# Prologue schedule rework: start-up step order, pairing of score-maximum steps with projection jobs, and the issue queue of the first K stack load

A Trainium2 kernel in raw Bass, reviewed for correctness before it was run.

## The reference

~~~python
import numpy as np
import jax
import jax.numpy as jnp
def _softmax(x, axis=-1):
    return jax.nn.softmax(x, axis=axis)
def _gelu(x):
    return jax.nn.gelu(x, approximate=True)
def _silu(x):
    return jax.nn.silu(x)
def _sigmoid(x):
    return jax.nn.sigmoid(x)
def _layernorm(x, axis=-1, eps=1e-05):
    m = jnp.mean(x, axis=axis, keepdims=True)
    v = jnp.var(x, axis=axis, keepdims=True)
    return (x - m) / jnp.sqrt(v + eps)
def _scatter_add(tgt, idx, src, axis=0):
    return tgt.at[idx].add(src)
def _segment_sum(src, seg, n):
    return jax.ops.segment_sum(src, seg, n)
kernel_name = 'mk_xattn_ffn_d1_seqx_r4_ca4cc9'
def setup_inputs(seed: int=0):
    np.random.seed(seed)
    _w = jnp.asarray
    def _rec_inputs():
        import jax
        import jax.numpy as jnp
        _rk = jax.random.key(seed)
        x = -0.0002928 + 1 * jax.random.normal(jax.random.fold_in(_rk, 1), (2, 512, 256), jnp.float32)
        _lenS = 512 - jax.random.randint(jax.random.fold_in(_rk, 7), (2,), 0, max(1, 512 // 4) + 1, jnp.int32)
        _lenS2 = 1024 - jax.random.randint(jax.random.fold_in(_rk, 8), (2,), 0, max(1, 1024 // 4) + 1, jnp.int32)
        _ctx_1024P = jax.random.normal(jax.random.fold_in(_rk, 11), (2, 16, 256), jnp.float32)
        _ctx_1024c = jax.random.dirichlet(jax.random.fold_in(_rk, 511), 0.3 * jnp.ones((16,), jnp.float32), (2, 1024))
        _ctx_1024t = jnp.einsum('bsk,bkd->bsd', _ctx_1024c, _ctx_1024P)
        _ctx_1024t = _ctx_1024t * jax.lax.rsqrt(jnp.mean(jnp.square(_ctx_1024t)) + 1e-12) * 0.953939
        ctx_1024 = -1.39393e-06 + 0.999914 * (_ctx_1024t + 0.3 * jax.random.normal(jax.random.fold_in(_rk, 611), (2, 1024, 256), jnp.float32))
        return (x, ctx_1024)
    x, ctx_1024 = _rec_inputs()
    def _L0_xattn_setup():
        import jax, jax.numpy as jnp
        import numpy as np
        D_EMB = 256
        N_HEAD = 16
        D_K = D_EMB // N_HEAD
        def _heads(x):
            B, S, _ = x.shape
            return x.reshape(B, S, N_HEAD, D_K).transpose(0, 2, 1, 3)
        key = jax.random.key(seed)
        ks = jax.random.split(key, 11)
        B, S = (2, 512)
        s = 1.0 / np.sqrt(D_EMB)
        inp = {'Q': jax.random.normal(ks[0], (B, S, D_EMB), jnp.float32), 'K': jax.random.normal(ks[1], (B, S, D_EMB), jnp.float32), 'V': jax.random.normal(ks[2], (B, S, D_EMB), jnp.float32), 'W_Q': jax.random.normal(ks[3], (D_EMB, D_EMB), jnp.float32) * s, 'b_Q': jax.random.normal(ks[4], (D_EMB,), jnp.float32) * s, 'W_K': jax.random.normal(ks[5], (D_EMB, D_EMB), jnp.float32) * s, 'b_K': jax.random.normal(ks[6], (D_EMB,), jnp.float32) * s, 'W_V': jax.random.normal(ks[7], (D_EMB, D_EMB), jnp.float32) * s, 'b_V': jax.random.normal(ks[8], (D_EMB,), jnp.float32) * s, 'W_O': jax.random.normal(ks[9], (D_EMB, D_EMB), jnp.float32) * s, 'b_O': jax.random.normal(ks[10], (D_EMB,), jnp.float32) * s}
        return inp
    _L0_xattn_all = _L0_xattn_setup()
    _L0_xattn_in = {k: v for k, v in _L0_xattn_all.items() if k in ('W_Q', 'b_Q', 'W_K', 'b_K', 'W_V', 'b_V', 'W_O', 'b_O')}
    del _L0_xattn_all
    def _L0_ffn_setup():
        import jax, jax.numpy as jnp
        import numpy as np
        D_MODEL = 256
        H_SHARED = 512
        H_ROUTED = 256
        N_EXPERTS = 8
        TOP_K = 2
        key = jax.random.key(seed)
        ks = jax.random.split(key, 8)
        B, T = (2, 512)
        sc_d = 1.0 / np.sqrt(D_MODEL)
        sc_hs = 1.0 / np.sqrt(H_SHARED)
        sc_hr = 1.0 / np.sqrt(H_ROUTED)
        return {'x': jax.random.normal(ks[0], (B, T, D_MODEL), dtype=jnp.float32), 'router_w': jax.random.normal(ks[1], (N_EXPERTS, D_MODEL), dtype=jnp.float32) * sc_d, 'router_bias': jnp.zeros((N_EXPERTS,), dtype=jnp.float32), 'sw1': jax.random.normal(ks[2], (D_MODEL, H_SHARED), dtype=jnp.float32) * sc_d, 'sw3': jax.random.normal(ks[3], (D_MODEL, H_SHARED), dtype=jnp.float32) * sc_d, 'sw2': jax.random.normal(ks[4], (H_SHARED, D_MODEL), dtype=jnp.float32) * sc_hs, 'ew1': jax.random.normal(ks[5], (N_EXPERTS, D_MODEL, H_ROUTED), dtype=jnp.float32) * sc_d, 'ew2': jax.random.normal(ks[6], (N_EXPERTS, H_ROUTED, D_MODEL), dtype=jnp.float32) * sc_hr}
    _L0_ffn_all = _L0_ffn_setup()
    _L0_ffn_in = {k: v for k, v in _L0_ffn_all.items() if k in ('router_w', 'router_bias', 'sw1', 'sw3', 'sw2', 'ew1', 'ew2')}
    del _L0_ffn_all
    return {'x': x, 'ctx_1024': ctx_1024, 'L0_xattn_W_Q': _L0_xattn_in['W_Q'], 'L0_xattn_b_Q': _L0_xattn_in['b_Q'], 'L0_xattn_W_K': _L0_xattn_in['W_K'], 'L0_xattn_b_K': _L0_xattn_in['b_K'], 'L0_xattn_W_V': _L0_xattn_in['W_V'], 'L0_xattn_b_V': _L0_xattn_in['b_V'], 'L0_xattn_W_O': _L0_xattn_in['W_O'], 'L0_xattn_b_O': _L0_xattn_in['b_O'], 'L0_ffn_router_w': _L0_ffn_in['router_w'], 'L0_ffn_router_bias': _L0_ffn_in['router_bias'], 'L0_ffn_sw1': _L0_ffn_in['sw1'], 'L0_ffn_sw3': _L0_ffn_in['sw3'], 'L0_ffn_sw2': _L0_ffn_in['sw2'], 'L0_ffn_ew1': _L0_ffn_in['ew1'], 'L0_ffn_ew2': _L0_ffn_in['ew2']}
def reference(x, ctx_1024, L0_xattn_W_Q, L0_xattn_b_Q, L0_xattn_W_K, L0_xattn_b_K, L0_xattn_W_V, L0_xattn_b_V, L0_xattn_W_O, L0_xattn_b_O, L0_ffn_router_w, L0_ffn_router_bias, L0_ffn_sw1, L0_ffn_sw3, L0_ffn_sw2, L0_ffn_ew1, L0_ffn_ew2):
    import jax
    import jax.numpy as jnp
    def _L0_xattn_ref(Q, K, V, W_Q, b_Q, W_K, b_K, W_V, b_V, W_O, b_O):
        import jax, jax.numpy as jnp
        import numpy as np
        D_EMB = 256
        N_HEAD = 16
        D_K = D_EMB // N_HEAD
        def _heads(x):
            B, S, _ = x.shape
            return x.reshape(B, S, N_HEAD, D_K).transpose(0, 2, 1, 3)
        q = _heads(Q @ W_Q.T + b_Q)
        k = _heads(K @ W_K.T + b_K)
        v = _heads(V @ W_V.T + b_V)
        scale = 1.0 / jnp.sqrt(jnp.asarray(D_K, q.dtype))
        scores = jnp.einsum('bhqd,bhkd->bhqk', q, k) * scale
        probs = jax.nn.softmax(scores, axis=-1)
        attn = jnp.einsum('bhqk,bhkd->bhqd', probs, v)
        B, H, S, d = attn.shape
        attn = attn.transpose(0, 2, 1, 3).reshape(B, S, H * d)
        return attn @ W_O.T + b_O
    def _L0_ffn_ref(x, router_w, router_bias, sw1, sw3, sw2, ew1, ew2):
        import jax, jax.numpy as jnp
        import numpy as np
        D_MODEL = 256
        H_SHARED = 512
        H_ROUTED = 256
        N_EXPERTS = 8
        TOP_K = 2
        B, T, C = x.shape
        xf = x.reshape(-1, C)
        shared_out = jax.nn.silu(xf @ sw1) * (xf @ sw3) @ sw2
        s = jax.nn.sigmoid((xf @ router_w.T).astype(jnp.float32))
        sel_scores = s + router_bias.astype(jnp.float32)
        _, topk_idx = jax.lax.top_k(sel_scores, TOP_K)
        s_sel = jnp.take_along_axis(s, topk_idx, axis=1)
        denom = s_sel.sum(axis=1, keepdims=True)
        gates = jnp.where(denom > 1e-09, s_sel / (denom + 1e-09), 1.0 / TOP_K).astype(x.dtype)
        one_hot = jax.nn.one_hot(topk_idx, N_EXPERTS, dtype=x.dtype)
        comb = jnp.einsum('nke,nk->ne', one_hot, gates)
        h = jax.nn.gelu(jnp.einsum('nd,edh->neh', xf, ew1), approximate=False)
        y = jnp.einsum('neh,ehd->ned', h, ew2)
        routed_out = jnp.einsum('ned,ne->nd', y, comb)
        return (shared_out + routed_out).reshape(B, T, C)
    x = x + _L0_xattn_ref(_layernorm(x, axis=-1), ctx_1024, ctx_1024, L0_xattn_W_Q, L0_xattn_b_Q, L0_xattn_W_K, L0_xattn_b_K, L0_xattn_W_V, L0_xattn_b_V, L0_xattn_W_O, L0_xattn_b_O)
    x = x + _L0_ffn_ref(_layernorm(x, axis=-1), L0_ffn_router_w, L0_ffn_router_bias, L0_ffn_sw1, L0_ffn_sw3, L0_ffn_sw2, L0_ffn_ew1, L0_ffn_ew2)
    return x
_drawn_inputs = setup_inputs
def setup_inputs(seed=0):
    import zlib
    import numpy as np
    out = dict(_drawn_inputs(seed))
    spreads = {'L0_ffn_router_bias': (0.0, 0.1)}
    factors = {}
    for name, (base, spread) in spreads.items():
        noise = np.random.default_rng([zlib.crc32(name.encode()), seed]).standard_normal(out[name].shape)
        drawn = base * np.exp(spread * noise) if base else spread * noise
        out[name] = jnp.asarray(drawn.astype(out[name].dtype))
    for name, factor in factors.items():
        out[name] = (out[name] * factor).astype(out[name].dtype)
    return out
~~~

## The kernel before

This version passed the check below.

Parts that the change does not touch are left out, as marked.

~~~python
from contextlib import ExitStack
import concourse.bass as bass
from concourse import mybir
F32 = mybir.dt.float32
F32R = mybir.dt.float32r
BF16 = mybir.dt.bfloat16
ALU = mybir.AluOpType
ACT = mybir.ActivationFunctionType
AX = mybir.AxisListType
P = 128
B, S, T, D = 2, 512, 1024, 256
NH, DK = 16, 16
NE, HS = 8, 512
N = 512
KT = D // P
GH = 4
NG = B * NH // GH
HG = NH // GH
QT = S // P
KP = T // P // 2
UG = GH * KP
NU = NG * UG
LEAD = 22
TERMS = 6
KROWS = TERMS * DK
EPS = 1e-5
BF16_ONES = 1.0 + 2.0 ** -9 - 2.0 ** -16
SLOTS = 3
PR = 8
HR = 7
EW = 6
def xattn_ffn(nc, x, ctxT, wqT, wkT, wvT, woP, smalls, bias_rows, sw1, sw3, sw2, ew1, ew2, out):
    splits = [("w", 0), ("c", 0, 0), ("c", 0, 1), ("w", 1), ("w", 2), ("c", 1, 0), ("c", 1, 1)]
    jobs = [("T", 0, 0, 0), ("T", 0, 1, 0), ("K", 0, 0, 0), ("K", 0, 0, 1), ("Q", 0, 0, 0),
            ("K", 0, 1, 0), ("K", 0, 1, 1), ("Q", 0, 1, 0)] + [("V", 0, i, 0) for i in range(4)]
    jobs += [("T", 1, 0, 0), ("T", 1, 1, 0)]
    for m in range(2):
        jobs += [("K", 1, m, 0), ("K", 1, m, 1), ("Q", 1, m, 0)]
    jobs += [("V", 1, i, 0) for i in range(4)] + [("B", 0, 0, 0)]
    NJ = len(jobs)
    POOL_MID = 9
    kq_jobs = [j for j in jobs if j[0] in "KQ"]
    kq_of = {j: c for c, j in enumerate(kq_jobs)}
    def job_frees(i, upto):
        return sum(1 for n in range(upto) if n % 4 == i)
    def around_unit(n):
        todo = []
        m = n + LEAD
        if m < NU:
            todo += [("max", m)]
        g1 = (m - UG - 2) // UG
        if (m - UG - 2) % UG == 0 and 0 < g1 < NG:
            todo += [("negmax", g1)]
        if n % 2 == 1 and n >= 5:
            q = n // 4 - 1
            if q < NU // 4:
                todo += [("pv", q, (n % 4) // 2)]
        g, r = n // UG - 1, n % UG
        if 0 <= g < NG:
            if r == 3:
                todo += [("evac", g)]
            if r == 5:
                todo += [("recip", g)]
            if g < NG - 1:
                if r == 9:
                    todo += [("sums", g)]
                if r == 11:
                    todo += [("norm", g)]
                if r == 14 and g % HG == HG - 1:
                    todo += [("oproj", g // HG)]
        if n == 6 * UG + 1:
            todo += [("stats2", 0)]
        if n == 6 * UG + 4:
            todo += [("rstd2", 0)]
        if n == 6 * UG + 6:
            todo += [("norm2", 0)]
        if n == 6 * UG + 9:
            todo += [("xpose2", 0)]
        if n == 6 * UG + 13:
            todo += [("router", 0)]
        return todo
    steps = [("stats", 0), ("split", 0), ("rstd", 0), ("split", 1), ("norm1", 0), ("split", 2), ("split", 3)]
    steps += [("job", 0), ("job", 1), ("job", 2), ("mid", 0), ("mid", 1), ("split", 4), ("job", 3), ("mid", 2), ("job", 4)]
    steps += [("stats", 1), ("mid", 3), ("rstd", 1), ("job", 5), ("mid", 4), ("norm1", 1), ("job", 6)]
    steps += [("mid", 5), ("ones", 0), ("job", 7), ("split", 5), ("mid", 6), ("split", 6), ("mid", 7), ("ones", 1)]
    m = 0
    for n in range(8, NJ):
        steps.append(("job", n))
        if n == 13:
            steps.append(("wo",))
        if m < UG and n >= 11:
            steps.append(("max", m))
            m += 1
        if n > 8:
            steps.append(("mid", n - 1))
    steps += [("mid", NJ - 1), ("clear",), ("ones", 2)] + [("max", i) for i in range(m, UG)]
    steps += [("negmax", 0)] + [("max", m) for m in range(UG, LEAD)]
    for n in range(NU + 6):
        if n < NU:
            steps.append(("unit", n))
        steps += around_unit(n)
    pairs = [(tb, k) for tb in range(2) for k in range(4 + NE)]
    steps += [("h", 0), ("h", 1), ("sums", NG - 1), ("norm", NG - 1), ("h", 2), ("h", 3), ("oproj", 1)]
    for p in range(4, len(pairs)):
        tb, k = pairs[p]
        if p == 6:
            steps += [("stats2", 1), ("rstd2", 1), ("norm2", 1)]
        steps.append(("h", p))
        if p == 8:
            steps += [("xpose2", 1)]
        if p == 9:
            steps += [("router", 1)]
        if k == 4:
            steps.append(("y", tb * (NE + 1)))
        elif k > 4:
            steps.append(("y", tb * (NE + 1) + k - 4))
        elif k == 0:
            steps.append(("y", tb * (NE + 1) - 1))
    steps.append(("y", 2 * (NE + 1) - 1))
    ring_at = {}
    for st in steps:
        if st[0] in ("max", "negmax", "sums", "oproj", "xpose2", "router", "y"):
            ring_at[st] = len(ring_at)
    def y_of_entry(i):
        tb, k = i // (4 + 2 * NE), i % (4 + 2 * NE)
        return tb * (NE + 1) + (0 if k < 4 else 1 + (k - 4) // 2)
    def entry_of_pair(p):
        tb, k = pairs[p]
        return tb * (4 + 2 * NE) + (k if k < 4 else 4 + 2 * (k - 4))
    NSW = 6
    NCH = NSW + 2 * 2 * NE
    sw_src = [sw1[0:P, :], sw1[P:D, :], sw3[0:P, :], sw3[P:D, :],
              sw2[0:2 * P, :].rearrange("(k p) n -> p k n", p=P), sw2[2 * P:, :].rearrange("(k p) n -> p k n", p=P)]
    EARLY = NSW + EW
    def chunk_src(c):
        if c < NSW:
            return sw_src[c]
        q = (c - NSW) // 2 % NE
        return (ew1, ew2)[(c - NSW) % 2][q].rearrange("(k p) n -> p k n", p=P)
    with ExitStack() as ctx:
        def sb(name, shape, dt):
            return ctx.enter_context(nc.sbuf_tensor(name, shape, dt))
        def sem(name):
            return ctx.enter_context(nc.semaphore(name))
        psum = ctx.enter_context(nc.psum_tensor("psum", [P, 8, N], F32))
# ... lines 146 to 149 left out
        SWH = sb("SWH", [P, NSW, 1024], F32R)
        WH = sb("WH", [P, 10, N], F32R)
        XT = sb("XT", [P, 8, N], F32R)
        PB = sb("PB", [P, PR, 2 * N], F32)
        VA = sb("VA", [P, B, 8, NH, DK + 1], F32)
        QS = [sb(f"QS{i}", [P, GH, S], BF16) for i in range(SLOTS)]
        KS = [sb(f"KS{i}", [P, GH, T], BF16) for i in range(SLOTS)]
        RAW = sb("RAW", [P, 2, N], F32)
        TMP = sb("TMP", [P, 4, N], F32)
        PARTS = sb("PARTS", [P, 2, 3, N], BF16)
# ... lines 160 to 163 left out
        rw_raw = small[:, 4 + HG:].rearrange("p (k e) -> p k e", k=KT)
        rows = sb("rows", [P, D + NE], F32)
        bo_sb, rb_sb = rows[:, 0:D], rows[:, D:]
        rw = sb("rw", [P, 2, KT, NE], F32R)
        ident = sb("ident", [P, P], F32)
        identb = sb("identb", [P, P], BF16)
        sel = sb("sel", [P, P], F32)
        stats = sb("stats", [P, 8, 6], F32)
        mv = sb("mv", [P, 8, 2], F32)
        ve = sb("ve", [P, 8], F32)
# ... lines 174 to 176 left out
        nt2 = sb("nt2", [P, 8], F32)
        rstd = sb("rstd", [P, 8], F32)
        negm = sb("negm", [P, 2, GH, QT], F32)
        nhl = sb("nhl", [P, 2, QT, 2, GH], BF16)
# ... lines 181 to 184 left out
        rsum16 = sb("rsum16", [P, GH * N // P], F32)
        xn = KS[2][:, :, :].bitcast(F32).rearrange("p a b -> p (a b)").rearrange("p (t d) -> p t d", d=D)
        craw = PB[:, 0:4, :].rearrange("p a b -> p (a b)").rearrange("p (k t) -> p k t", k=KT)
        wraw = PB[:, 4:6, :].rearrange("p a b -> p (a b)").rearrange("p (w k n) -> p w k n", w=4, k=KT)
# ... lines 189 to 192 left out
        WK, WQ, WV = 0, 1, 2
# ... lines 194 to 196 left out
        U, RC, RU = TMP[:, 0, :], TMP[:, 1, :], TMP[:, 3, :]
# ... lines 198 to 203 left out
        qs_d = nc.dram_tensor("qs_d", (B, 2, 3, 2, DK, GH, S), BF16, kind="Internal").ap()
        ks_d = nc.dram_tensor("ks_d", (B, 2, 3, 2, DK, GH, T), BF16, kind="Internal").ap()
# ... lines 206 to 212 left out
        const_step = sem("const_step")
        ones = sem("ones")
        acc_zero = sem("acc_zero")
        var_ready = sem("var_ready")
# ... lines 217 to 230 left out
        kq_split = sem("kq_split")
        kq_stored = [sem(f"kq_stored{c}") for c in range(len(kq_jobs))]
        stk_loaded = [sem(f"stk_loaded{i}") for i in range(SLOTS)]
        bias_loaded = [sem(f"bias_loaded{i}") for i in range(2)]
        ring_full = sem("ring_full")
# ... lines 236 to 249 left out
        su_recip = sem("su_recip")
        ru_loaded = sem("ru_loaded")
        ru_zero = sem("ru_zero")
        rt_exp = sem("rt_exp")
        h_full = sem("h_full")
        h_free = [sem(f"h_free{i}") for i in range(2)]
        g_ready = sem("g_ready")
        ht_ready = sem("ht_ready")
        stored = sem("stored")
        block = ctx.enter_context(nc.Block())
        def ring_bank(st, i=0):
            return bank[4 + 2 * (ring_at[st] % 2) + i]
        def kq_count(b, m):
            return 3 * (2 * b + m)
        @block.sync
        def _(sp):
            cT = ctxT.rearrange("(k p) t -> p k t", p=P)
            xt = x.rearrange("(t p) d -> p t d", p=P)
            sp.dma_start(x_sb[:, 0:4, :], xt[:, 0:4, :]).then_inc(ld_x[0], 16)
            sp.dma_start(wraw[:, WK], wkT.rearrange("(k p) n -> p k n", p=P)).then_inc(ld_w[WK], 16)
            for tb in range(2):
                sp.dma_start(craw[:, :, tb * N:(tb + 1) * N], cT[:, :, tb * N:(tb + 1) * N]).then_inc(ld_ctx[tb], 16)
            sp.dma_start(wraw[:, WQ], wqT.rearrange("(k p) n -> p k n", p=P)).then_inc(ld_w[WQ], 16)
            sp.dma_start(small[:, :], smalls).then_inc(ld_small, 16)
            sp.dma_start(x_sb[:, 4:8, :], xt[:, 4:8, :]).then_inc(ld_x[1], 16)
            sp.dma_start(wraw[:, WV], wvT.rearrange("(k p) n -> p k n", p=P)).then_inc(ld_w[WV], 16)
            sp.dma_start(craw[:, :, T:], cT[:, :, T:]).then_inc(ld_ctx[2], 16)
            sp.dma_start(woraw, woP).then_inc(ld_wo, 16)
            sp.dma_start(rows[:, :], bias_rows.rearrange("(a n) -> a n", a=1).broadcast_to([P, D + NE]))\
              .then_inc(ld_rows, 16)
            def load_stack(g):
                b, hg, s = g // HG, g % HG, g % SLOTS
                if hg % 2 == 0:
                    for c in range(kq_count(b, hg // 2), kq_count(b, hg // 2) + 3):
                        sp.wait_ge(kq_stored[c], 16)
                if g == 2:
                    sp.wait_ge(jobs_done, jobs.index(("T", 1, 1, 0)) + 1)
                if g >= SLOTS:
                    sp.wait_ge(scores_done, 2 * UG * (g - SLOTS + 1))
                row = 0
                for n in (3, 2, 1):
                    rows = slice(row, row + n * DK)
                    sp.dma_start(QS[s][rows, :, :].rearrange("r j t -> r (j t)"),
                                 qs_d[b, hg // 2, 3 - n:4 - n, hg % 2].rearrange("o d j t -> o d (j t)")
                                 .broadcast_to([n, DK, GH * S])).then_inc(stk_loaded[s], 16)
                    sp.dma_start(KS[s][rows, :, :].rearrange("r j t -> r (j t)"),
                                 ks_d[b, hg // 2, 0:n, hg % 2].rearrange("p d j t -> p d (j t)"))\
                        .then_inc(stk_loaded[s], 16)
                    row += n * DK
            def load_bias(g):
                sp.wait_ge(ring_empty, ring_at[("negmax", g)] + 1)
                for c in range(2):
                    sp.dma_start(QS[g % SLOTS][KROWS + c:KROWS + c + 1, :, :],
                                 nrow[GH * c:GH * c + GH, g % 2, :]).then_inc(bias_loaded[g % 2], 16)
            def load_chunk(c):
                if c == 0:
                    sp.wait_ge(kq_stored[11], 16)
                if c >= 2:
                    sp.wait_ge(w_split, c - 1)
                dst = RAW[:, c % 2, :]
                if c >= 4:
                    dst = dst.rearrange("p (k n) -> p k n", k=2)
                sp.dma_start(dst, chunk_src(c)).then_inc(wraw_loaded[c % 2], 16)
            for c, (kind, b, m, tb) in enumerate(kq_jobs):
                sp.wait_ge(kq_split, c + 1)
                dst = qs_d[b, m] if kind == "Q" else ks_d[b, m, :, :, :, :, tb * N:(tb + 1) * N]
                sp.dma_start(dst.rearrange("p l d j t -> (l d j) p t"), parts[c % 3])\
                    .then_inc(kq_stored[c], 16)
                if c == 2:
                    load_stack(0)
                if c == 4:
                    load_stack(1)
                if c == 8:
                    load_stack(2)
            load_bias(0)
            for g in range(NG):
                if g + 1 < NG:
                    load_bias(g + 1)
                if g + SLOTS < NG:
                    load_stack(g + SLOTS)
                sp.wait_ge(u_ready, g + 1)
                sp.dma_start(sums16[:, :], U[DK::32, :]).then_inc(su_loaded, 16)
                sp.wait_ge(su_recip, g + 1)
                sp.dma_start(RU[DK::32, :], rsum16[:, :]).then_inc(ru_loaded, 16)
                for c in range(2 * g, min(2 * g + 2, EARLY)):
                    load_chunk(c)
            for c in range(EARLY, NCH):
                load_chunk(c)
            for tb in range(2):
                sp.wait_ge(ring_empty, ring_at[("y", (tb + 1) * (NE + 1) - 1)] + 1)
                sp.dma_start(out.rearrange("(t p) d -> p t d", p=P)[:, 4 * tb:4 * tb + 4, :],
                             x_sb[:, 4 * tb:4 * tb + 4, :]).then_inc(stored, 16)
            sp.wait_ge(stored, 32)
        @block.gpsimd
        def _(pool):
# ... lines 345 to 351 left out
            sv = sel[:, :].rearrange("p (a i) -> p a i", a=4)
            pool.affine_select(out=sv, in_=sv, compare_op=ALU.not_equal, fill=1.0, base=-DK,
                               pattern=[[-32, 4], [0, 32]], channel_multiplier=1).then_inc(consts, 1)
            pool.memset(RU, 0.0).then_inc(ru_zero, 1)
            pool.memset(VA[:, :, :, :, DK:DK + 1], 1.0).then_inc(consts, 1)
            for e in range(NE):
                pool.memset(desc[:, e:e + 1], float(NE - e)).then_inc(consts, 1)
            thirds = 0
            for st in steps:
                if st[0] == "split" and splits[st[1]][0] == "c":
                    _, b, tb = splits[st[1]]
                    c0 = b * T + tb * N
# ... lines 364 to 366 left out
                    lows = 2 * b + tb + 1
                elif st[0] == "mid" and jobs[st[1]][0] in "KQ":
                    n = st[1]
                    c = kq_of[jobs[n]]
                    if c >= POOL_MID:
                        pool.wait_ge(kq_hi, c + 1)
# ... lines 373 to 381 left out
                    thirds += 1
                elif st[0] == "ones":
                    pool.wait_ge(consts, 3 + 1 + NE)
                    pool.wait_ge(kq_split, thirds)
                    pool.wait_ge(ctx_lo, lows)
                    if st[1] == 2:
                        pool.wait_ge(pool_split, 2)
                        pool.wait_ge(jobs_done, jobs.index(("T", 1, 1, 0)) + 1)
                    pool.memset(KS[st[1]][KROWS:KROWS + 2, :, :].bitcast(F32), BF16_ONES).then_inc(ones, 1)
                    pool.wait_ge(ones, st[1] + 1)
                elif st[0] == "wo":
                    pool.wait_ge(ld_small, 16)
# ... lines 394 to 399 left out
            pool.wait_ge(xn_ready, 8)
            pool.wait_ge(job_free[(NJ - 1) % 4], job_frees((NJ - 1) % 4, NJ))
            for t in range(8):
                pool.tensor_tensor(x_sb[:, t, :], x_sb[:, t, :], bo_sb[:, :], ALU.add).then_inc(bo_added, 1)
            def split_chunk(c):
                pool.wait_ge(wraw_loaded[c % 2], 16 * (c // 2 + 1))
                if c < NSW:
                    hi, lo = SWH[:, c, 0:N], SWH[:, c, N:]
                else:
                    s = (c - NSW) % EW
                    hi, lo = R1[:, s, 0:N], R1[:, s, N:]
                    if c == NSW:
                        pool.wait_ge(jobs_done, NJ)
                    if c >= EARLY:
                        q = (c - EARLY) // 2
# ... lines 415 to 418 left out
            for g in range(NG):
                for c in range(2 * g, min(2 * g + 2, EARLY)):
                    split_chunk(c)
                pool.wait_ge(a_hi, g + 1)
# ... lines 423 to 426 left out
        def _(act):
# ... lines 428 to 430 left out
            def split_high(i):
                it = splits[i]
                if it[0] == "w":
                    act.wait_ge(ld_w[it[1]], 16)
                    act.activation(w_hl[it[1]][0], wraw[:, it[1]], ACT.Copy).then_inc(split_hi, 1)
                else:
                    act.wait_ge(ld_ctx[it[2] if it[1] == 0 else 2], 16)
                    c0 = it[1] * T + it[2] * N
                    act.activation(ctx_hl[0][:, :, c0:c0 + N], craw[:, :, c0:c0 + N], ACT.Copy).then_inc(split_hi, 1)
            def job(n):
                kind, b, m, tb = jobs[n]
                if kind == "T":
                    act.wait_ge(jobs_done, n + 1)
                    act.activation(xt_hl[0][:, m, b, :], bank[n % 4][:, :], ACT.Copy).then_inc(xt_hi, 1)
                if kind == "V":
                    act.wait_ge(jobs_done, n + 1)
                    act.activation(VA[:, b, 2 * m:2 * m + 2, :, 0:DK],
                                   bank[n % 4].rearrange("p (t h d) -> p t h d", t=2, h=NH), ACT.Copy)\
                       .then_inc(job_free[n % 4], 1)
                if kind in "KQ":
                    c = kq_of[jobs[n]]
                    act.wait_ge(jobs_done, n + 1)
                    if c == 0:
                        act.wait_ge(ld_small, 16)
                    if c >= 3:
                        act.wait_ge(kq_split, c - 2)
                        act.wait_ge(kq_stored[c - 3], 16)
                    bias = bqk[:, m:m + 1] if kind == "Q" else bqk[:, 2 + m:3 + m]
                    act.activation(TMP[:, c % 3, :], bank[n % 4][:, :], ACT.Identity, bias=bias).then_inc(kq_hi, 1)
                    act.activation(parts[c % 3][:, 0, :], bank[n % 4][:, :], ACT.Identity, bias=bias)\
                        .then_inc(job_free[n % 4], 1)
            def unit(n):
                if n >= PR:
                    act.wait_ge(pv_done, 2 * (n // 4) - 2)
                elif n == 0:
                    act.wait_ge(pool_split, 2)
                    act.wait_ge(w_lo, 3)
                    act.wait_ge(ctx_lo, 4)
                for i in range(2):
                    act.wait_ge(scores_done, 2 * n + i + 1)
                    act.activation(PB[:, n % PR, i * N:(i + 1) * N], bank[(2 * n + i) % 3], ACT.Exp,
                                   scale=DK ** -0.5).then_inc(exp_done, 1)
            def hidden(p):
                tb, k = pairs[p]
                act.wait_ge(h_full, p + 1)
                if p == 0:
                    act.wait_ge(pv_done, 2 * (NU // 4 - 1))
                for i in range(1 if k < 4 else 2):
                    e = entry_of_pair(p) + i
                    if e >= 4:
                        act.wait_ge(ht_ready, e - 3)
                    act.activation(PB[:, e % 4, N:], bank[2 * (p % 2) + i], ACT.Silu if k < 4 else ACT.Gelu)\
                       .then_inc(g_ready, 1)
            for st in steps:
                if st[0] == "split":
                    split_high(st[1])
                elif st[0] == "job":
                    job(st[1])
                elif st[0] in ("rstd", "rstd2"):
                    deviation(st[1] + (1 if st[0] == "rstd" else 3), slice(4 * st[1], 4 * st[1] + 4))
                elif st[0] == "unit":
                    unit(st[1])
                elif st[0] == "evac":
                    g = st[1]
                    act.wait_ge(pv_done, 2 * (g + 1) * KP)
                    if g:
                        act.wait_ge(ring_empty, ring_at[("sums", g - 1)] + 1)
                    else:
                        act.wait_ge(kq_split, len(kq_jobs))
                        act.wait_ge(acc_zero, 1)
                    act.activation(U, acc, ACT.Copy).then_inc(u_ready, 1)
                elif st[0] == "norm":
                    g = st[1]
                    act.wait_ge(ring_empty, ring_at[("sums", g)] + 1)
                    if g == 0:
                        act.wait_ge(jobs_done, NJ)
                    if g == HG:
                        act.wait_ge(ring_full, ring_at[("oproj", 0)] + 1)
                    act.activation(ao[g % HG][0], RC, ACT.Copy).then_inc(a_hi, 1)
                elif st[0] == "xpose2":
                    b = st[1]
                    act.wait_ge(ring_full, ring_at[st] + 1)
                    for i in range(2):
                        act.activation(xt_hl[0][:, i, b, :], ring_bank(st, i), ACT.Copy).then_inc(t2_hi, 1)
                elif st[0] == "router":
                    b = st[1]
                    act.wait_ge(rt_logits, b + 1)
                    act.activation(rt[:, 1, 4 * b:4 * b + 4], rt[:, 0, 4 * b:4 * b + 4], ACT.Exp, scale=-1.0)\
                       .then_inc(rt_exp, 1)
                elif st[0] == "h":
                    hidden(st[1])
        @block.vector
        def _(dve):
            chain = [0]
            def link(ins):
                chain[0] += 1
                ins.then_inc(dve_chain, 1)
                dve.wait_ge(dve_chain, chain[0])
            def layer_stats(tiles):
                for t in tiles:
                    last = dve.bn_stats(stats[:, t, :], x_sb[:, t, :])
                link(last)
                for t in tiles:
                    last = dve.bn_aggr(mv[:, t, :], stats[:, t, :])
                link(last)
                ts = slice(tiles[0], tiles[-1] + 1)
                dve.tensor_scalar(ve[:, ts], mv[:, ts, 1], EPS, None, ALU.add).then_inc(var_ready, 1)
            def refine_rstd(n, ts):
# ... lines 539 to 542 left out
                link(dve.tensor_scalar(nt1[:, ts], nt2[:, ts], -0.5, 1.5, ALU.mult, ALU.add))
                link(dve.tensor_tensor(rstd[:, ts], rstd0[:, ts], nt1[:, ts], ALU.mult))
            def normalise(t):
                dve.tensor_scalar(xn[:, t, :], x_sb[:, t, :], mv[:, t, 0:1], rstd[:, t:t + 1],
                                  ALU.subtract, ALU.mult).then_inc(xn_ready, 1)
            def split_low(i):
                it = splits[i]
                if it[0] == "w":
                    dve.wait_ge(split_hi, i + 1)
                    dve.tensor_tensor(w_hl[it[1]][1], wraw[:, it[1]], raw(w_hl[it[1]][0]), ALU.subtract)\
                        .then_inc(w_lo, 1)
            def job(n):
                kind, b, m, tb = jobs[n]
                if kind == "T":
                    i = 2 * b + m
                    dve.wait_ge(xt_hi, i + 1)
                    dve.tensor_tensor(xt_hl[1][:, m, b, :], bank[n % 4][:, :], raw(xt_hl[0][:, m, b, :]), ALU.subtract)\
                        .then_inc(job_free[n % 4], 1)
                if kind in "KQ" and kq_of[jobs[n]] < POOL_MID:
                    c = kq_of[jobs[n]]
                    dve.wait_ge(kq_hi, c + 1)
                    dve.wait_ge(job_free[n % 4], n // 4 + 1)
# ... lines 565 to 571 left out
            def route(st):
# ... lines 573 to 593 left out
                def first_max(oh):
                    link(dve.tensor_reduce(col(0), sel_, AX.X, ALU.max))
                    link(dve.tensor_tensor(eq, sel_, bc(col(0)), ALU.is_equal))
                    link(dve.tensor_tensor(w_, eq, bc(dsv), ALU.mult))
                    link(dve.tensor_reduce(col(1), w_, AX.X, ALU.max))
                    link(dve.tensor_tensor(oh, w_, bc(col(1)), ALU.is_equal))
                first_max(oh)
# ... lines 601 to 613 left out
            def hidden(p):
                tb, k = pairs[p]
                for i in range(1 if k < 4 else 2):
                    e = entry_of_pair(p) + i
                    gt = PB[:, e % 4, N:]
# ... lines 619 to 629 left out
            def add_y(y):
                tb, k = y // (NE + 1), y % (NE + 1)
                ring_wait(("y", y))
                for t in range(4):
                    src = ring_bank(("y", y), t // 2)[:, (t % 2) * D:(t % 2 + 1) * D]
                    dst = x_sb[:, 4 * tb + t, :]
                    if k == 0:
                        last = dve.tensor_tensor(dst, src, dst, ALU.add)
                    else:
                        last = dve.scalar_tensor_tensor(out=dst, in0=src, scalar=comb[:, 4 * tb + t, k - 1:k],
                                                        in1=dst, op0=ALU.mult, op1=ALU.add)
# ... lines 641 to 644 left out
            def maxima(m):
                g, r = m // UG, m % UG
                ring_wait(("max", m))
                k0 = 4 + 2 * (ring_at[("max", m)] % 2)
                dve.tensor_reduce(negm[:, g % 2, r // QT, r % QT:r % QT + 1],
                                  psum[:, k0:k0 + 2, :].rearrange("p a n -> p (a n)"), AX.X, ALU.max, negate=True)\
                   .then_inc(ring_empty, 1)
                if r == UG - 1:
                    dve.wait_ge(ring_empty, ring_at[("max", m)] + 1)
                    nv = negm[:, g % 2].rearrange("p j q -> p q j")
                    link(dve.tensor_copy(nhl[:, g % 2, :, 0, :], nv))
                    dve.tensor_tensor(nhl[:, g % 2, :, 1, :], nv, nhl[:, g % 2, :, 0, :], ALU.subtract)\
                       .then_inc(negm_ready, 1)
            def xt_low(i, b, src):
                dve.wait_ge(t2_hi, 2 * b + i + 1)
                return dve.tensor_tensor(xt_hl[1][:, i, b, :], src, raw(xt_hl[0][:, i, b, :]), ALU.subtract)
            for st in steps:
                if st[0] == "mid":
                    job(st[1])
                elif st[0] == "clear":
                    dve.wait_ge(job_free[3], job_frees(3, NJ))
                    dve.memset(acc, 0.0).then_inc(acc_zero, 1)
                elif st[0] == "split":
                    split_low(st[1])
                elif st[0] == "stats":
                    dve.wait_ge(ld_x[st[1]], 16)
                    layer_stats(range(4 * st[1], 4 * st[1] + 4))
                elif st[0] == "norm1":
                    refine_rstd(1 + st[1], slice(4 * st[1], 4 * st[1] + 4))
                    for t in range(4 * st[1], 4 * st[1] + 4):
# ... lines 675 to 679 left out
                elif st[0] == "norm2":
                    b = st[1]
                    if b == 0:
                        dve.wait_ge(scores_done, 2 * 6 * UG)
                    refine_rstd(3 + b, slice(4 * b, 4 * b + 4))
                    for t in range(4 * b, 4 * b + 4):
# ... lines 686 to 691 left out
                elif st[0] == "router":
                    route(st)
                elif st[0] == "max":
                    maxima(st[1])
                elif st[0] == "negmax":
                    g = st[1]
                    ring_wait(st)
# ... lines 699 to 730 left out
        def _(pe):
            def product(dst, a_hl, b_hl, first=True, last=True):
                for i, (u, v) in enumerate(((0, 0), (0, 1), (1, 0))):
                    r = pe.matmul(dst, a_hl[u], b_hl[v], start=first and i == 0, stop=last and i == 2)
                return r
            def job(n):
                kind, b, m, tb = jobs[n]
                o = bank[n % 4]
                if n >= 4:
                    pe.wait_ge(job_free[n % 4], n // 4)
                if kind == "B":
                    pe.wait_ge(ld_small, 16)
                    pe.wait_ge(ld_wo, 16)
                    for hg in range(HG):
                        r = pe.matmul(o[:, 0:D], bv_sb[:, hg:hg + 1].broadcast_to([P, P]), woraw[:, hg, :],
                                      start=(hg == 0), stop=(hg == HG - 1))
                elif kind == "T":
                    pe.wait_ge(xn_ready, 4 * b + 4)
# ... lines 749 to 758 left out
                elif kind == "Q":
                    pe.wait_ge(w_lo, 2)
                    for kt in range(KT):
                        t = jobs.index(("T", b, kt, 0))
                        pe.wait_ge(job_free[t % 4], t // 4 + 1)
                    for kt in range(KT):
                        r = product(o[:, :], [w[:, kt, m * P:(m + 1) * P] for w in w_hl[WQ]],
                                    [t[:, kt, b, :] for t in xt_hl], kt == 0, kt == KT - 1)
                else:
                    pe.wait_ge(w_lo, 3)
                    pe.wait_ge(ctx_lo, 2 * b + (1 if m < 2 else 2))
                    for t in range(2):
                        c0 = b * T + (2 * m + t) * P
# ... lines 772 to 775 left out
            def ring_wait(st):
                if ring_at[st] >= 2:
                    pe.wait_ge(ring_empty, ring_at[st] - 1)
            for st in steps:
                if st[0] == "job":
                    job(st[1])
                elif st[0] == "unit":
                    n = st[1]
                    g, r = n // UG, n % UG
                    kp, j = r // GH, r % GH
                    s = g % SLOTS
                    if r == 0:
                        pe.wait_ge(bias_loaded[g % 2], 32 * (g // 2 + 1))
                        if g < SLOTS:
                            pe.wait_ge(ones, g + 1)
                        pe.wait_ge(stk_loaded[s], 96 * (g // SLOTS + 1))
                    for i in range(2):
                        t = 2 * n + i
                        if t < 3:
                            pe.wait_ge(job_free[t], job_frees(t, NJ))
                        else:
                            pe.wait_ge(exp_done, t - 2)
                        k0 = (2 * kp + i) * P
                        pe.matmul(bank[t % 3], KS[s][0:KROWS + 2, j, k0:k0 + P], QS[s][0:KROWS + 2, j, :],
                                  start=True, stop=True).then_inc(scores_done, 1)
                elif st[0] == "max":
                    m = st[1]
                    g, r = m // UG, m % UG
                    s, j, qt = g % SLOTS, r // QT, r % QT
                    if r == 0:
                        pe.wait_ge(stk_loaded[s], 96 * (g // SLOTS + 1))
                    ring_wait(st)
                    for half in range(2):
                        last = pe.matmul(ring_bank(st, half), QS[s][0:KROWS, j, qt * P:(qt + 1) * P],
                                         KS[s][0:KROWS, j, half * N:(half + 1) * N], start=True, stop=True)
                    last.then_inc(ring_full, 1)
                elif st[0] == "negmax":
                    g = st[1]
                    ring_wait(st)
# ... lines 815 to 821 left out
                elif st[0] == "pv":
                    q, kk = st[1:]
                    g, kp = q // KP, q % KP
                    if kk == 0:
                        pe.wait_ge(exp_done, 2 * (4 * q + 4))
                        if kp == 0:
                            if g:
                                pe.wait_ge(u_ready, g)
                            else:
                                pe.wait_ge(acc_zero, 1)
                    b, hg = g // HG, g % HG
                    for j in range(GH):
                        last = pe.matmul(acc[32 * j:32 * j + DK + 1, :], VA[:, b, 2 * kp + kk, GH * hg + j, :],
                                         PB[:, (4 * q + j) % PR, kk * N:(kk + 1) * N],
                                         start=(kp == 0 and kk == 0), stop=(kp == KP - 1 and kk == 1))
                    last.then_inc(pv_done, 1)
                elif st[0] == "sums":
# ... lines 839 to 843 left out
                elif st[0] == "oproj":
# ... lines 845 to 848 left out
                    for i in range(2):
                        o = ring_bank(st, i)
                        for t in range(2):
                            t0 = (2 * i + t) * P
                            for hg in range(HG):
                                last = product(o[:, t * D:(t + 1) * D], [a[:, t0:t0 + P] for a in ao[hg]],
                                               [w[:, hg, :] for w in wo_hl], hg == 0, hg == HG - 1)
                    last.then_inc(ring_full, 1)
                elif st[0] == "xpose2":
# ... lines 858 to 875 left out
                elif st[0] == "h":
# ... lines 877 to 881 left out
                    if p == 1:
                        pe.wait_ge(u_ready, NG)
                    if tb and k == 0:
                        pe.wait_ge(ring_empty, ring_at[("xpose2", 1)] + 1)
                    if p >= 2:
# ... lines 887 to 923 left out
_OUTS = [((1024, 256), 'float32')]
def kernel(**inputs):
# ... lines 926 to 952 left out
    for name, v in data.items():
        v = _np.ascontiguousarray(v)
        arrays[f"in_{name}_dram"] = v
        args.append(nc.dram_tensor(f"in_{name}_dram", v.shape, _mybir.dt.from_np(v.dtype), kind="ExternalInput").ap())
    args.append(nc.dram_tensor("out_0_dram", (B * S, D), F32, kind="ExternalOutput").ap())
# ... lines 958 to 961 left out
~~~

## The change

The change shortens the start-up phase before the first attention unit. The three K loads of stack 0 move from the SP queue to the ACT queue, so they can start once the two K stores have landed, and the second half of the layer-norm statistics is pushed behind the first K/Q splits. Group 0's score maxima run two per projection job from job 12. Its `negmax` step is placed right after the last K/Q job, so the remaining V jobs overlap with the first maxima of group 1.

~~~diff
--- before.py
+++ after.py
@@ -37,8 +37,9 @@
     for m in range(2):
         jobs += [("K", 1, m, 0), ("K", 1, m, 1), ("Q", 1, m, 0)]
     jobs += [("V", 1, i, 0) for i in range(4)] + [("B", 0, 0, 0)]
     NJ = len(jobs)
+    LAST_KQ = jobs.index(("Q", 1, 1, 0))
     POOL_MID = 9
     kq_jobs = [j for j in jobs if j[0] in "KQ"]
     kq_of = {j: c for c, j in enumerate(kq_jobs)}
     def job_frees(i, upto):
@@ -80,22 +81,27 @@
             todo += [("router", 0)]
         return todo
     steps = [("stats", 0), ("split", 0), ("rstd", 0), ("split", 1), ("norm1", 0), ("split", 2), ("split", 3)]
     steps += [("job", 0), ("job", 1), ("job", 2), ("mid", 0), ("mid", 1), ("split", 4), ("job", 3), ("mid", 2), ("job", 4)]
-    steps += [("stats", 1), ("mid", 3), ("rstd", 1), ("job", 5), ("mid", 4), ("norm1", 1), ("job", 6)]
-    steps += [("mid", 5), ("ones", 0), ("job", 7), ("split", 5), ("mid", 6), ("split", 6), ("mid", 7), ("ones", 1)]
+    steps += [("mid", 3), ("load_k",), ("mid", 4), ("stats", 1), ("job", 5), ("rstd", 1), ("job", 6), ("mid", 5)]
+    steps += [("norm1", 1), ("ones", 0), ("job", 7), ("split", 5), ("mid", 6), ("split", 6), ("mid", 7), ("ones", 1)]
     m = 0
     for n in range(8, NJ):
         steps.append(("job", n))
         if n == 13:
             steps.append(("wo",))
-        if m < UG and n >= 11:
+        for _ in range(min(2, UG - m) if n >= 12 else 0):
             steps.append(("max", m))
             m += 1
         if n > 8:
             steps.append(("mid", n - 1))
-    steps += [("mid", NJ - 1), ("clear",), ("ones", 2)] + [("max", i) for i in range(m, UG)]
-    steps += [("negmax", 0)] + [("max", m) for m in range(UG, LEAD)]
+        if n == LAST_KQ:
+            steps += [("mid", n)] + [("max", i) for i in range(m, UG)] + [("negmax", 0)]
+            m = UG
+        if n > LAST_KQ:
+            steps.append(("max", m))
+            m += 1
+    steps += [("mid", NJ - 1), ("clear",), ("ones", 2)] + [("max", i) for i in range(m, LEAD)]
     for n in range(NU + 6):
         if n < NU:
             steps.append(("unit", n))
         steps += around_unit(n)
@@ -291,11 +297,12 @@
                     rows = slice(row, row + n * DK)
                     sp.dma_start(QS[s][rows, :, :].rearrange("r j t -> r (j t)"),
                                  qs_d[b, hg // 2, 3 - n:4 - n, hg % 2].rearrange("o d j t -> o d (j t)")
                                  .broadcast_to([n, DK, GH * S])).then_inc(stk_loaded[s], 16)
-                    sp.dma_start(KS[s][rows, :, :].rearrange("r j t -> r (j t)"),
-                                 ks_d[b, hg // 2, 0:n, hg % 2].rearrange("p d j t -> p d (j t)"))\
-                        .then_inc(stk_loaded[s], 16)
+                    if g:
+                        sp.dma_start(KS[s][rows, :, :].rearrange("r j t -> r (j t)"),
+                                     ks_d[b, hg // 2, 0:n, hg % 2].rearrange("p d j t -> p d (j t)"))\
+                            .then_inc(stk_loaded[s], 16)
                     row += n * DK
             def load_bias(g):
                 sp.wait_ge(ring_empty, ring_at[("negmax", g)] + 1)
                 for c in range(2):
@@ -485,8 +492,16 @@
                 if st[0] == "split":
                     split_high(st[1])
                 elif st[0] == "job":
                     job(st[1])
+                elif st[0] == "load_k":
+                    for c in range(2):
+                        act.wait_ge(kq_stored[c], 16)
+                    for i, n in enumerate((3, 2, 1)):
+                        row = sum((3, 2, 1)[:i]) * DK
+                        act.dma_start(KS[0][row:row + n * DK, :, :].rearrange("r j t -> r (j t)"),
+                                      ks_d[0, 0, 0:n, 0].rearrange("p d j t -> p d (j t)"))\
+                            .then_inc(stk_loaded[0], 16)
                 elif st[0] in ("rstd", "rstd2"):
                     deviation(st[1] + (1 if st[0] == "rstd" else 3), slice(4 * st[1], 4 * st[1] + 4))
                 elif st[0] == "unit":
                     unit(st[1])
~~~

## The check

The check is the build for the chip, then a run in the instruction-level simulator with its race detector on. The run must end, and the outputs must be finite and agree with the reference within bounds. The ways it can end:

A. it passes
B. a data race: two accesses to the same memory (SBUF, PSUM or DRAM) that nothing orders, a PSUM bank conflict among them
C. a semaphore race: a wait that different increments can meet, or an increment or clear that is not ordered with a wait and can change what the wait sees
D. deadlock or hang: instructions wait on each other for ever, whether the build finds the cycle, the simulator stops, or the run times out
E. NaN or inf turns up in an output or on the way
F. wrong values: finite, but they differ from the reference by more than the check allows
G. a read of memory that was never written or still holds another tile's data, or an access out of bounds
H. the build refuses the kernel: no space, an operand or instruction that the hardware rules do not allow, or a check of the builder such as low-precision accumulation
I. the chip stops the program with an error

## The review, before the run

The job list has 25 entries. K/Q jobs are 2–7 (c = 0–5) and 14–19 (c = 6–11), so `LAST_KQ` is 19.

**Step list, the place least to be trusted.** In the loop over n:
- n = 12 to 19 emits max 0–15, two per trip.
- At n = 19 the unchanged line `steps.append(("mid", n - 1))` emits mid 18. The new branch `steps += [("mid", n)] + ...` then emits mid 19 and `negmax 0`.
- At n = 20 the unchanged `if n > 8:` line emits `("mid", 19)` again. Nothing removes it.

Mid 19 is therefore in the list twice, and Pool, ACT, DVE and PE each replay that list.

Job 19 is c = 11. DVE skips it because of `kq_of[jobs[n]] < POOL_MID`, and ACT and PE ignore "mid". Pool handles c >= 9, so it emits the split of c = 11 twice. Between the two emissions lie only `negmax 0` and job 20, which give Pool nothing to do.

**What the second pass does.**
- `pool.wait_ge(kq_hi, c + 1)` is already met at 12.
- The body is partly omitted. By its role it derives the middle and low bf16 parts from `TMP[:, 2, :]`, writes them into `parts[2]` and increments `kq_split`.
- The first pass brings `kq_split` to 12. SP then passes `sp.wait_ge(kq_split, c + 1)` and its store DMA reads all of `parts[2]`, signalling `kq_stored[11]`.
- The second Pool pass writes `parts[2]` again with no visible wait on `kq_stored[11]`. The usual guard for reusing that buffer, `act.wait_ge(kq_stored[c - 3], 16)`, sits on ACT in the next K/Q job that uses it, three K/Q jobs later, and none exists after c = 11.

A Pool write and a DMA read of the same SBUF bytes are unordered. The page "DMA: Bandwidth & Descriptors" makes only the full completion count proof that a transfer is done.

If the residual is formed in place in `TMP`, the second pass also subtracts the high part twice and the stored Q pieces may be wrong. Even if the pass is idempotent, the access pair remains unordered.

**No hang from the duplicate.** `thirds` counts 13 by `ones 2`, and Pool's extra increment should supply the 13th. Other waits on `kq_split` need at most 12.

**Load of K stack 0.** ACT waits for `kq_stored[0]` and `kq_stored[1]`, the two stores that fill `ks_d[0, 0, :, 0]`. SP issues three Q loads and ACT three K loads, so 6 × 16 = 96 matches `stk_loaded[0]`. The next increments belong to g = 3, behind `scores_done`. `ones 0` writes rows 96–97 and the loads write rows 0–95. Safe.

**ACT blocking in load_k.** `kq_stored[1]` needs DVE mid 3, which needs ACT job 3. That job precedes `load_k`, and SP reaches the store without depending on later ACT work. No cycle.

**stats/rstd/norm1 for tiles 4–7.** DVE and ACT see the same relative order, and `norm1 1` still precedes T job 12. Safe.

**Maxima and ring.** Trips n = 20–24 emit max 16–20 and the tail emits 21. Each of 0–21 appears once, and unit 0 continues with 22. `negmax 0` has ring index 16, and both PE and DVE derive it from the same list. PE's `negmax 0` follows max 15 on DVE, so the needed `negm_ready` can arrive. Ring banks 4–7 are disjoint from job banks 0–3.

**Job banks.** Job 16 needs mid 12 (at n = 13), and job 17 needs mid 13 (at n = 14). Job 23 needs ACT's job 19, whose `kq_stored[8]` comes from mid 16. No cycle.

**load_bias(0).** It still comes after all K/Q stores on SP and writes rows 96–97 of `QS[0]`, while the maxima read rows 0–95. Safe.

**Numerics, shapes, build.** No new operand form appears apart from a plain DMA on the ACT queue.

Chances: A 6%, B 80%, C 3%, D 3%, E 1%, F 5%, G 1%, H 1%, I 0%.

Forecast: B

## The result

The version failed with a data race.

~~~text
RaceCondition: Single-core race (core 0)
READ(TMP) without proper synchronization with prior op WRITE(TMP) which is Pool instruction #50, but this READ is only synchronized with Pool instructions through #48.
Prior Instruction I-377 :  PL TensorTensor wait:S[job_free3]>=5 out=[dt.float32@TMP_set+1024:[[2048, 128], [1, 512]]] in=[dt.float32@TMP_set+1024:[[2048, 128], [1, 512]], dt.bfloat16@RAW_set:[[2048, 128], [1, 512]]] op=AluOpType.subtract  update:S[kq_rest]++1
Current Instruction I-379 :  PL TensorScalarPtr wait:S[kq_rest]>=3 out=[dt.bfloat16@RAW_set+512:[[2048, 128], [1, 512]]] in=[dt.float32@TMP_set+1024:[[2048, 128], [1, 512]], 1, 1] op0=AluOpType.mult reverse0=False op1=AluOpType.mult reverse1=False apply_transpose=False is_tensor_scalar_addr=False is_scalar_tensor_tensor=False is_tensor_tensor_scan=False negate_second_output=False  update:S[kq_mid]++1
~~~

## The repair

A later version passed the same check. Against the failing version:

~~~diff
--- before.py
+++ after.py
@@ -86,19 +86,19 @@
     steps += [("norm1", 1), ("ones", 0), ("job", 7), ("split", 5), ("mid", 6), ("split", 6), ("mid", 7), ("ones", 1)]
     m = 0
     for n in range(8, NJ):
         steps.append(("job", n))
         if n == 13:
             steps.append(("wo",))
         for _ in range(min(2, UG - m) if n >= 12 else 0):
             steps.append(("max", m))
             m += 1
-        if n > 8:
+        if n > 8 and n != LAST_KQ + 1:
             steps.append(("mid", n - 1))
         if n == LAST_KQ:
             steps += [("mid", n)] + [("max", i) for i in range(m, UG)] + [("negmax", 0)]
             m = UG
         if n > LAST_KQ:
             steps.append(("max", m))
             m += 1
     steps += [("mid", NJ - 1), ("clear",), ("ones", 2)] + [("max", i) for i in range(m, LEAD)]
     for n in range(NU + 6):
~~~

## Why

**The fault.** The change adds a branch at the last K/Q job, `if n == LAST_KQ:`, which emits `("mid", n)` at once. The older lines `if n > 8:` and `steps.append(("mid", n - 1))` were left as they stood.

The 25 jobs put K/Q at 2–7 and 14–19, so `LAST_KQ` is 19. Trip n = 19 emits mid 18 and then mid 19. Trip n = 20 emits `("mid", n - 1)`, which is mid 19 again.

DVE skips this step because job 19 has c = 11 and `kq_of[jobs[n]] < POOL_MID` is false. Pool takes `if c >= POOL_MID:` and runs the split of c = 11 twice.

**How the message arises.**
- Pool owns c = 9, 10 and 11, which are jobs 17, 18 and 19. The printed subtract raises `kq_rest` by one and the printed multiply waits for `kq_rest` >= 3. That is the count after the third Pool split, so the threshold follows c and not the number of passes.
- The first pass for c = 11 raises `kq_rest` from 2 to 3, and its multiply is held until exactly that increment. In that pass the wait would order the read.
- In the second pass the subtract raises `kq_rest` from 3 to 4, but the multiply still waits for 3. The earlier pass has already met that value, so nothing holds the read behind the new write.

The printed operands agree. `S[job_free3]>=5` is `n // 4 + 1` for job 19, whose bank is 19 % 4 = 3. `TMP_set+1024` is the third 512-element row of `TMP`, since 11 % 3 = 2.

"Pool instruction #50" against "through #48" fits a second pass that follows a first pass of #47 to #49, whose last wait was on #48's `kq_mid` increment. The body of the Pool split is among the lines left out, so this numbering is an inference.

**A second consequence.** The tool line shows the subtract working in place: its output and first input are the same `TMP` row. After the first pass the row holds the remainder. The second pass subtracts the high part from it again and writes the result into the middle part of `parts[2]`.

The first pass ends by bringing `kq_split` to 12, which lets SP issue the store of that buffer. No line shown makes the second pass wait for that store. The tool stopped on the `TMP` pair and did not report this one.

**The repair.** The one changed line is `if n > 8 and n != LAST_KQ + 1:`. It drops the trailing mid at n = 20 only.

Mid 18 and mid 19 still come at n = 19, and mid 20 at n = 21, so each mid from 8 to 24 appears once. `kq_rest` ends at 3 and each threshold again names its own increment. This cures the cause, because the extra split is gone, and the later version passed the same check.

The doubled maxima, the earlier `negmax`, the moved `stats`/`norm1` steps and the K loads on the ACT queue are all unchanged by the repair. They have no part in the fault.

**Not settled.** The runs do not show whether the failing version would also have given wrong values. They do not show either which further pairs the detector would have named.

## On a chip

It could do harm: the second in-place subtract leaves a wrong remainder, and Pool may write a wrong middle part into `parts[2]` before or while SP's store reads it; this rests on the code and the operands in the tool message, not on a chip run. The reported pair itself may be harmless, since both instructions cover the same 128 partitions, and the Trainium skill's "GPSIMD Engine Reference" names stale reads where a different core wrote the partitions.

## The review in hindsight

The review found the cause and chose the right letter. The deciding step was listing the trips: at n = 19 the new branch emits mid 19, and "At n = 20 the unchanged `if n > 8:` line emits `("mid", 19)` again." It then checked per engine who acts on the step and found only Pool.

The pair it predicted is not the one reported. It named the second pass's write to `parts[2]` against SP's store. The tool stopped earlier, inside the second pass, on a `TMP` read not ordered after the `TMP` write just before it. The `kq_rest` wait lies in lines left out, so that pair could not be read off.

The principle was nonetheless in its own remark that `pool.wait_ge(kq_hi, c + 1)` "is already met at 12". A wait whose threshold is computed from c is already met in a repeated pass, and that includes waits between Pool's own instructions, which then no longer order the new write before the read. Its conditional about an in-place residual was borne out by the tool's operands.

## What to carry to other kernels

When a step is moved earlier in a generated schedule, list the steps the generator now emits around the special trip and check that each appears exactly once. The old emission must be removed where the new one is added. A semaphore threshold computed from a step's index names one particular increment: run the step twice with a semaphore that is not lowered in between, and the second pass finds such a wait already met. A wait on one of the step's own increments then no longer orders the second pass, even between two instructions of one engine. In-place updates and buffers already released to a DMA are the next things to check in a repeated step.
